# A change to a kernel

A Trainium2 kernel in raw Bass. Each change is traced through the code before it is run; then its result is given, and at the end why.

## The inputs

The reference program's inputs, by name, type and shape:

~~~text
x: float32 [2, 1024, 256]
ctx_1024: float32 [2, 154, 256]
mask_1x1xSxS2_bk1: bool [1, 1, 1024, 154]
L0_xattn_Wq: float32 [256, 1024]
L0_xattn_bq: float32 [1024]
L0_xattn_Wk: float32 [256, 1024]
L0_xattn_bk: float32 [1024]
L0_xattn_Wv: float32 [256, 1024]
L0_xattn_bv: float32 [1024]
L0_xattn_Wo: float32 [1024, 256]
L0_xattn_bo: float32 [256]
L0_ffn_norm_g: float32 [256]
L0_ffn_norm_b: float32 [256]
L0_ffn_slot_g: float32 [256]
L0_ffn_slot_b: float32 [256]
L0_ffn_scale: float32 [1]
L0_ffn_slot_embeds: float32 [16, 64, 256]
L0_ffn_Wg: float32 [16, 256, 512]
L0_ffn_bg: float32 [16, 512]
L0_ffn_Wu: float32 [16, 256, 512]
L0_ffn_bu: float32 [16, 512]
L0_ffn_Wd: float32 [16, 512, 256]
L0_ffn_bd: float32 [16, 256]
~~~

## The kernel

This version passes the check below. Parts that the changes do not touch are left out, as marked.

~~~python
from contextlib import ExitStack
import concourse.bass as bass
from concourse import mybir
P = 128
F32 = mybir.dt.float32
F32R = mybir.dt.float32r
BF16 = mybir.dt.bfloat16
U8 = mybir.dt.uint8
ALU = mybir.AluOpType
ACT = mybir.ActivationFunctionType
AX = mybir.AxisListType.X
EPS = 1e-5
# ... lines 13 to 25 stand in the diff
N2_AT = 20
A_LATE = 2
# ... lines 28 to 35 left out
def attention_schedule(groups, quads):
    steps = groups * quads
    order = []
    for n in range(steps + 2):
        g, q = divmod(n, quads)
        now, nxt, last, before = n < steps, n + 1 < steps, 1 <= n <= steps, n >= 2
        norm, result = q == 1 and g + 1 < groups, q == 1 and g >= 1
        parts = {"Q0": [("Q", n + 1, 0)] * nxt, "Q1": [("Q", n + 1, 1)] * nxt,
                 "S00": [("S", n, 0, 0)] * now, "S01": [("S", n, 0, 1)] * now,
                 "S10": [("S", n, 1, 0)] * now, "S11": [("S", n, 1, 1)] * now,
                 "R0": [("R", n, 0)] * now, "R1": [("R", n - 1, 1)] * last,
                 "T0": [("T", n - 1, 0)] * last, "T1": [("T", n - 1, 1)] * last, "T2": [("T", n - 1, 2)] * last,
                 "PV0": [("PV", n - 2, 0)] * before, "PV1": [("PV", n - 2, 1)] * before,
                 "LN": [("LN", g + 1)] * norm, "XN": [("XN", g + 1)] * norm,
                 "Y0": [("Y", g - 1, 0)] * result, "Y1": [("Y", g - 1, 1)] * result,
                 "xT0": [("xT", g + 1, 0)] * (q == quads - 2 and g + 1 < groups and now),
                 "xT1": [("xT", g + 1, 1)] * (q == quads - 2 and g + 1 < groups and now)}
        for part in STEP.split():
            order += parts[part]
    return order
def later(order, by):
    at = [i + by.get(ev, by.get(ev[0], 0)) for i, ev in enumerate(order)]
    return [order[i] for i in sorted(range(len(order)), key=lambda i: (at[i], i))]
def program(nc, io):
    x, ctx, mask = io["x"], io["ctx_1024"], io["mask_1x1xSxS2_bk1"]
    Wq, bq, Wk, bk = (io["L0_xattn_" + n] for n in ("Wq", "bq", "Wk", "bk"))
    Wv, bv, Wo, bo = (io["L0_xattn_" + n] for n in ("Wv", "bv", "Wo", "bo"))
    norm_g, norm_b, slot_g, slot_b = (io["L0_ffn_" + n] for n in ("norm_g", "norm_b", "slot_g", "slot_b"))
    scale, slot_embeds = io["L0_ffn_scale"], io["L0_ffn_slot_embeds"]
    Wg, bg, Wu, bu, Wd, bd = (io["L0_ffn_" + n] for n in ("Wg", "bg", "Wu", "bu", "Wd", "bd"))
    out, logits_dram = io["out"], io["logits"]
    B, N, D = x.shape
    SK = ctx.shape[1]
    DM = Wq.shape[1]
    DH = 64
    E, SLOTS, _ = slot_embeds.shape
    F = Wg.shape[2]
    KD = D // P
    TILES = B * N // P
    TB = N // P
    GROUPS = TILES // 2
    PAIRS = DM // P
    QUADS = PAIRS // 2
    TAIL = SK - P
    PK = 2 * SK
    T4 = 4 * TAIL
    ES = E * SLOTS
    ST = ES // P
# ... lines 84 to 93 stand in the diff
        at = (t + 1) * len(tail) // ST
        tail.insert(min(at + t, len(tail)), ("seT", t))
    head = attention[:last_q + 1]
    norms = [("SA",)] + [("SB", t) for t in range(ST)]
    for k, ev in enumerate(norms):
        head.insert(head.index(("S", GROUPS // B * QUADS + 1 + k, 0, 0)), ev)
    tail = tail[:N2_AT] + [("N2", 0), ("N2", 1), ("N2", 2)] + tail[N2_AT:] + [("x2T", 0)]
# ... lines 101 to 106 stand in the diff
        logits += [("A", i)] * (i < TILES - A_LATE)
        logits += {TB: [("MX", 0, 0)], TB + 2: [("MB", 0, 0), ("MX", 0, 1)], TB + 4: [("MB", 0, 1)],
                   TB + 5: [("E", 0)], TB + 6: [("E", 1)], TB + 7: [("E", 2)]}.get(i, [])
# ... lines 110 to 131 left out
    acc_no, t_no, s_no, high_no, v_no, tail_no = {}, {}, {}, {}, {}, {}
    for ev in prologue + attention + logits + slots + experts + combine:
        if ev[0] in ("cT", "K", "V", "xT", "Q", "PV", "Y", "seT", "x2T", "MX", "MB", "D", "sT", "HT", "EO", "CO"):
# ... lines 135 to 143 left out
        if ev[0] in ("cT", "K", "xT", "Q", "PV", "seT", "x2T", "sT", "HT"):
            high_no[ev] = len(high_no)
    top = ExitStack()
    top.enter_context(nc.allow_non_contiguous_dma(reason="three bias vectors, one value a partition"))
    def sb(stack, name, shape, dt=F32):
# ... lines 149 to 154 stand in the diff
    ident16 = sb(top, "ident16", [P, P], BF16)
    ones = sb(top, "ones", [P, P])
    x1 = sb(top, "x1", [P, TILES, D])
# ... lines 158 to 161 left out
    mv2 = sb(top, "mv2", [P, TILES, 2])
    rstd2 = sb(top, "rstd2", [P, TILES])
# ... lines 164 to 170 stand in the diff
    def small(name, half, at, shape, dt=F32):
        return nc.alloc_sbuf_tensor_at(name, shape, dt, offset=room + 4 * (half * PAIRS * PK + at))
    bo_b = sb(att, "bo_b", [P, D])
    bq_c = sb(att, "bq_c", [P, PAIRS])
# ... lines 175 to 181 stand in the diff
    vt = halves(att, "vt", [T4, B, QUADS, 4 * DH])
    xn = sb(att, "xn", [P, 2, D])
# ... lines 184 to 191 left out
    xT = halves(att, "xT", [P, KD, 2 * P])
    qT = halves(att, "qT", [P, 2, 2, 2 * P])
    expo = sb(att, "expo", [P, 2, 2, 2, 2, SK])
# ... lines 195 to 201 stand in the diff
    cT = halves(pro, "cT", [P, KD, B, SK])
    cT4 = halves(pro, "cT4", [P, KD, B, 4, TAIL])
    v_f = sb(pro, "v_f", [T4, 2, 4 * DH])
    quad_mask = sb(pro, "quad_mask", [T4, 4, DH])
# ... lines 206 to 227 left out
    at = (ST + 1) * D
# ... lines 229 to 242 left out
    BW = 2 * F + D
# ... lines 244 to 247 left out
    hT = halves(ex, "hT", [P, 2, FT, P])
    lraw = sb(ex, "lraw", [P, 3, ES])
# ... lines 250 to 257 stand in the diff
    cb.close()
    ffn.close()
    assert NS + NT + NA == 8 and NA <= 4
# ... lines 261 to 270 stand in the diff
    d_lld = [sem(f"d_lld{i}") for i in range(3)]
    d_out = [sem(f"d_out{i}") for i in range(2)]
# ... lines 273 to 280 stand in the diff
    recip_ready, norm_ready = sem("recip_ready"), sem("norm_ready")
    t_full, t_high, t_free = sem("t_full"), sem("t_high"), sem("t_free")
    mv2_ready, rstd2_ready = sem("mv2_ready"), sem("rstd2_ready")
    dve_step, pool_step = sem("dve_step"), sem("pool_step")
    se_var, se_rstd, se_ready = sem("se_var"), sem("se_rstd"), sem("se_ready")
    x2_centered, x2_ready, x2_high, x2_low = sem("x2_centered"), sem("x2_ready"), sem("x2_high"), sem("x2_low")
    l_full, l_ready, amax_ready, colmax_ready = sem("l_full"), sem("l_ready"), sem("amax_ready"), sem("colmax_ready")
    diag_ready = sem("diag_ready")
    d_shift, d_exp, d_high, d_low = (sem(s) for s in ("d_shift", "d_exp", "d_high", "d_low"))
    w_high, first_low, gate_low, up_low, down_low, b_high, b_low = (sem(s) for s in (
        "w_high", "first_low", "gate_low", "up_low", "down_low", "b_high", "b_low"))
    gu_full, gate_ready, hid_ready = sem("gu_full"), sem("gate_ready"), sem("hid_ready")
    c_ready, ct_full, ct_high, ct_low, out_ready = (sem(s) for s in (
# ... lines 294 to 296 left out
    def wait_used(eng, ev):
        eng.wait_ge(acc_free, acc_no[ev] + 1)
    def wait_done(eng, ev):
        eng.wait_ge(acc_full, acc_no[ev] + 1)
    def low_made(e, w):
        if w == 0:
            return (first_low, e + 1) if e < 2 else (gate_low, e - 1)
        return (up_low if w == 1 else down_low), e + 1
# ... lines 305 to 351 stand in the diff
        sp.dma_start(sb_b[:], slot_b.unsqueeze(0).to_broadcast([P, D])).then_inc(d_se, 16)
        sp.dma_start(sc_b[:], scale.unsqueeze(0).to_broadcast([P, 1])).then_inc(d_se, 16)
        l_t = logits_dram.rearrange("(t p) s -> p t s", p=P)
        for i in range(TILES):
            sp.wait_ge(l_ready, i + 1)
            sp.dma_start(l_t[:, i], lsb[:, i]).then_inc(d_lst, 16)
        sp.wait_ge(d_shift, ST)
        sp.wait_ge(colmax_ready, TB)
        sp.wait_ge(amax_ready, TB)
        sp.wait_ge(d_lst, 16 * TILES)
        for bias, at in ((bg, 0), (bu, F), (bd, 2 * F)):
            sp.dma_start(b_raw[:, at:at + bias.shape[1]], bias).then_inc(d_bias, 16)
        for i, (e, w) in enumerate(pieces):
            if i >= RAW:
                sp.wait_ge(w_high, i - RAW + 1)
                e0, w0 = pieces[i - RAW]
                sp.wait_ge(*low_made(e0, w0))
# ... lines 369 to 372 left out
        sp.wait_ge(acc_free, SLOTS_END)
        for i in range(TILES + STORE_LAG):
            if i < TILES:
                if i >= 3:
                    sp.wait_ge(ct_full, 2 * (i - 2))
                sp.dma_start(lraw[:, i % 3], l_t[:, i]).then_inc(d_lld[i % 3], 16)
            if i >= STORE_LAG:
                o = i - STORE_LAG
                sp.wait_ge(out_ready, o + 1)
                sp.dma_start(out_t[:, o], outb[:, o % 2]).then_inc(d_out[o % 2], 16)
        for s in d_out:
            sp.wait_ge(s, 16 * TILES // 2)
    @block.gpsimd
    def _(pool):
        steps = [0]
        def link(ins):
            steps[0] += 1
            ins.then_inc(pool_step, 1)
            pool.wait_ge(pool_step, steps[0])
        link(pool.memset(ident[:], 0.0))
# ... lines 393 to 426 stand in the diff
            elif ev[0] == "R":
                _, n, pp = ev
# ... lines 429 to 476 left out
        for ev in prologue + attention + later(logits + slots, LATER_SLOTS_POOL):
            step(ev)
        wait_used(pool, ("D", B * ST - 1))
        for e, w in pieces:
# ... lines 481 to 484 left out
            high, low = weight_piece(e, w)
            pool.tensor_tensor(low, w_raw[:, i % RAW].rearrange("p (k n) -> p k n", k=KD if w == 0 else FT), high,
                               ALU.subtract).then_inc(gate_low if w == 0 else down_low, 1)
    @block.scalar
    def _(act):
# ... lines 490 to 505 stand in the diff
            if e >= 2:
# ... lines 507 to 522 stand in the diff
                ins.then_inc(acc_high, 1)
            elif ev[0] == "V":
                _, b, c, t = ev
                if t == 0:
                    wait_done(act, ev)
# ... lines 528 to 534 stand in the diff
            elif ev[0] == "Q":
# ... lines 536 to 542 stand in the diff
                s = s_no[ev]
                act.wait_ge(s_min, s + 1)
# ... lines 545 to 549 left out
            elif ev[0] == "T":
                _, n, t = ev
# ... lines 552 to 558 stand in the diff
                act.copy(pT[0][0:rows, n % 2, 2 * t:2 * t + tiles],
                         ps[0:rows, NS + k % NT, 0:tiles * 2 * P].rearrange("p (t n) -> p t n", t=tiles))\
                    .then_inc(t_high, 1)
# ... lines 562 to 567 stand in the diff
                high_half(ev, seT[0][:, :, t * P:(t + 1) * P], acc(no)[:, 0:2 * P].rearrange("p (k s) -> p k s", k=KD))
            elif ev[0] == "x2T":
                i = ev[1]
                high_half(ev, x2T[0][:, i % 2], acc(no)[:, 0:2 * P].rearrange("p (k s) -> p k s", k=KD))
                if i == 0:
                    act.wait_ge(acc_free, ATT_END)
# ... lines 574 to 583 left out
            elif ev[0] == "H":
# ... lines 585 to 587 left out
                elif n == 0:
                    act.wait_ge(x2_low, TILES)
# ... lines 590 to 619 left out
            elif ev[0] == "CT":
                _, i, c = ev
# ... lines 622 to 631 left out
        for ev in prologue + attention_act + later(logits + slots, LATER_SLOTS_ACT):
# ... lines 633 to 642 left out
        for ev in later(experts, LATER_EXPERTS_ACT) + combine:
            step(ev)
    @block.vector
    def _(dve):
        steps = [0]
        def link(ins):
            steps[0] += 1
            ins.then_inc(dve_step, 1)
            dve.wait_ge(dve_step, steps[0])
        def low_half(ev, dst, src, high, bias=None):
            dve.wait_ge(acc_high, high_no[ev] + 1)
            if bias is None:
                dve.tensor_tensor(dst, src, high, ALU.subtract).then_inc(acc_free, 1)
            else:
                dve.scalar_tensor_tensor(out=dst, in0=src, scalar=bias, in1=high, op0=ALU.add, op1=ALU.subtract)\
                    .then_inc(acc_free, 1)
        dve.memset(eps[:], EPS)
        dve.memset(mhalf[:], -0.5)
        dve.memset(ones[:], 1.0).then_inc(const_dve, 1)
        def weights_low(e):
            for w in ((0, 1) if e < 2 else (1,)):
                i = piece_no[e, w]
                high, low = weight_piece(e, w)
# ... lines 666 to 697 stand in the diff
                                                   in1=kbd[at, :, 0, p, cols], op0=ALU.add, op1=ALU.subtract)
                ins.then_inc(acc_free, 1)
            elif ev[0] == "V":
                _, b, c, t = ev
                if t == 0:
                    src = acc(no).rearrange("p (q a d) -> p q a d", q=4, a=2)
                    view = [v[:, b, 4 * c:4 * c + 4, :].rearrange("p q (a d) -> p q a d", a=3)[:, :, 0:3:2] for v in vm]
                    dve.wait_ge(v_high, v_no[ev] + 1)
                    dve.tensor_tensor(view[1], src, view[0], ALU.subtract).then_inc(acc_free, 1)
                else:
# ... lines 708 to 724 stand in the diff
                for j in range(2):
                    ins = dve.bn_aggr(bmv[:, j], bst[:, j])
                ins.then_inc(var_ready, 1)
            elif ev[0] == "XN":
# ... lines 729 to 731 left out
                if g:
                    wait_done(dve, ("xT", g - 1, 1))
# ... lines 734 to 737 left out
            elif ev[0] == "xT":
                low_half(ev, xT[1][:, ev[2]], acc(no)[:, 0:2 * P], xT[0][:, ev[2]])
            elif ev[0] == "Q":
# ... lines 741 to 747 stand in the diff
                s = s_no[ev]
                dve.wait_ge(s_full, s + 1)
                if s == 0:
                    dve.wait_ge(mask_ready, 1)
# ... lines 752 to 759 left out
            elif ev[0] == "R":
                _, n, pp = ev
                dve.wait_ge(s_exp, s_no[("S", n, pp, 1)] + 1)
# ... lines 763 to 765 left out
            elif ev[0] == "T":
                _, n, t = ev
# ... lines 768 to 774 stand in the diff
                                  pT[0][0:rows, n % 2, 2 * t:2 * t + tiles], ALU.subtract).then_inc(t_free, 1)
# ... lines 776 to 781 stand in the diff
                i = 2 * g + j
                wait_done(dve, ev)
                dve.wait_ge(xbo_ready, g + 1)
                dve.tensor_tensor(x1[:, i], acc(no)[:, 0:D], x1[:, i], ALU.add).then_inc(acc_free, 1)
# ... lines 786 to 788 left out
            elif ev[0] == "SA":
                dve.wait_ge(d_se, 64)
# ... lines 791 to 827 left out
            elif ev[0] == "L":
# ... lines 829 to 833 left out
                first = lsb[:, i] if i % TB == 0 else colmax[:, b]
# ... lines 835 to 838 left out
            elif ev[0] == "MX":
                _, b, c = ev
# ... lines 841 to 849 left out
            elif ev[0] == "MB":
                _, b, c = ev
# ... lines 852 to 867 left out
            elif ev[0] == "sT":
                b, t = divmod(ev[1], ST)
                dve.wait_ge(acc_high, high_no[ev] + 1)
                for k in range(KD):
                    at = (slice(None), k, slice(2 * t, 2 * t + 2), b)
# ... lines 873 to 903 left out
            elif ev[0] == "CT":
                _, i, c = ev
                k = 2 * i + c
                dve.wait_ge(ct_high, k + 1)
                at = (slice(None), i % 2, slice(4 * c, 4 * c + 4))
                dve.tensor_tensor(combT[1][at].rearrange("p t n -> p (t n)"), ps[:, k % 4, :],
                                  combT[0][at].rearrange("p t n -> p (t n)"), ALU.subtract).then_inc(ct_low, 1)
            elif ev[0] == "CO":
# ... lines 912 to 917 left out
                dve.scalar_tensor_tensor(out=outb[:, i % 2], in0=acc(no)[:, 0:D], scalar=crec[:, i:i + 1],
                                         in1=x1[:, i], op0=ALU.mult, op1=ALU.add).then_inc(out_ready, 1)
                dve.wait_ge(out_ready, i + 1)
                dve.engine_nop().then_inc(acc_free, 1)
        for ev in prologue + attention_dve + later(logits + slots, LATER_SLOTS_DVE):
# ... lines 923 to 931 stand in the diff
        dve.wait_ge(b_high, 1)
        dve.tensor_tensor(b_row[32:32 + E], b_raw[:], b_row[0:E], ALU.subtract).then_inc(b_low, 1)
        weights_low(1)
        for ev in later(experts, LATER_EXPERTS_DVE) + combine:
            step(ev)
    @block.tensor
    def _(pe):
        def bank(ev):
            no = acc_no[ev]
            if no >= NA:
# ... lines 942 to 948 stand in the diff
                    pe.matmul(ps[:, 0, :], ident16[:], ident16[:].unsqueeze(1).to_broadcast([P, 4, P]),
                              start=True, stop=True)
# ... lines 951 to 956 stand in the diff
                                       ident[0:TAIL, 0:TAIL])
                ins.then_inc(acc_full, 1)
            elif ev[0] == "K":
                p = ev[1]
# ... lines 961 to 983 stand in the diff
                                        start=(n == 0 and k == 0), stop=(n == 2 and k == KD - 1))
                ins.then_inc(acc_full, 1)
            elif ev[0] == "xT":
                _, g, k = ev
# ... lines 988 to 992 left out
            elif ev[0] == "Q":
                _, n, pp = ev
                g, q = divmod(n, QUADS)
                p = 2 * q + pp
# ... lines 997 to 1003 stand in the diff
                                        start=(r == 0 and k == 0), stop=(r == 2 and k == KD - 1))
                ins.then_inc(acc_full, 1)
            elif ev[0] == "S":
                _, n, pp, j = ev
# ... lines 1008 to 1016 stand in the diff
                dst = ps[:, s_i % NS, 0:PK]
                for r, (s, m) in enumerate(PASSES):
# ... lines 1019 to 1021 left out
            elif ev[0] == "T":
                _, n, t = ev
# ... lines 1024 to 1036 left out
            elif ev[0] == "PV":
                _, n, pp = ev
                g, q = divmod(n, QUADS)
                b, p = 2 * g // TB, 2 * q + pp
                dst = bank(ev)
# ... lines 1042 to 1047 stand in the diff
                                  start=(r == 0 and h == 0), stop=False)
                    ins = pe.matmul(dst[:, 0:2 * P], vt[s][:, b, q, pp * P:(pp + 1) * P], pT[m][0:T4, n % 2, 4],
                                    start=False, stop=(r == 2))
                ins.then_inc(acc_full, 1)
            elif ev[0] == "Y":
                _, g, j = ev
                dst = bank(ev)
                for p in range(PAIRS):
# ... lines 1056 to 1062 stand in the diff
                ins.then_inc(acc_full, 1)
            elif ev[0] == "seT":
# ... lines 1065 to 1093 left out
            elif ev[0] == "MX":
                _, b, c = ev
# ... lines 1096 to 1101 left out
            elif ev[0] == "MB":
                _, b, c = ev
# ... lines 1104 to 1166 left out
            elif ev[0] == "CT":
                _, i, c = ev
# ... lines 1169 to 1189 left out
        for ev in prologue + attention + logits + slots + experts + combine:
# ... lines 1191 to 1196 left out
def kernel(**inputs):
# ... lines 1198 to 1203 left out
    for name in _INS:
        a = _np.ascontiguousarray(inputs[name])
        arrays[f"in_{name}_dram"] = a
        io[name] = nc.dram_tensor(f"in_{name}_dram", a.shape, _mybir.dt.from_np(a.dtype), kind="ExternalInput").ap()
    shape = inputs["x"].shape
    slots = inputs["L0_ffn_slot_embeds"].shape
    io["out"] = nc.dram_tensor("out_0_dram", shape, _mybir.dt.float32, kind="ExternalOutput").ap()
    io["logits"] = nc.dram_tensor("logits_dram", (shape[0] * shape[1], slots[0] * slots[1]),
# ... lines 1212 to 1215 left out
~~~

## The check

Each version is built for the chip and then run in the instruction-level simulator with its race detector on. The run must end, and the outputs must be finite and agree with the reference within bounds. A version can fail by a data race, a semaphore race, a deadlock, NaN or inf, wrong values, a read of memory that it has not written, or a refusal by the build. The simulator fills memory that was never written with NaN and refuses most reads of bytes that still belong to an earlier tile. The race detector takes semaphore waits and drains, with what follows from them, as order. Queue order serves between TensorE's matmuls and transposes, except in the row-tile case below; on another engine it does not order a compute instruction's write after an earlier compute instruction's read, whatever the distance. It also counts as data races, when nothing orders them, two engines on one PSUM bank and 32-partition quadrant, reads included; two matmuls from different row tiles of one tiling mode into one bank and quadrant; and two Pool instructions in which different Q7 cores both read or both write the same 16 partitions, the cores being counted from each operand's start partition. A wait on an engine's compute instruction covers its earlier compute instructions. Most reads of SBUF or PSUM bytes last written under another tensor's name are refused, padding included.

## Change 1, to the kernel above

~~~diff
--- before.py
+++ after.py
@@ -13,13 +13,27 @@
 MASKED = -1e30
 FAR = 3e38
 NS, NT, NA = 3, 2, 3
-WARM = 16
+WK, WV, WQ, WO = range(4)
 PROLOGUE = [
-    ('K', 0), ('split', 1), ('zeros',), ('K', 2), ('K', 1), ('K', 3), ('K', 4), ('K', 5), ('LN', 0), ('XN', 0),
-    ('K', 6), ('K', 7), ('split', 2), ('V', 0, 0, 0), ('xT', 0, 0), ('V', 0, 0, 1), ('xT', 0, 1), ('V', 0, 1, 1),
-    ('V', 0, 1, 0), ('mask',), ('Q', 0, 0), ('Q', 0, 1), ('V', 1, 0, 0), ('V', 1, 0, 1), ('V', 1, 1, 1),
-    ('V', 1, 1, 0), ('split', 3),
+    ("warm", 4), ("zeros", 0), ("zeros", 1), ("cT", 0), ("split", WK, 0), ("cT", 1), ("warm", 4), ("LN", 0), ("K", 0),
+    ("split", WQ, 0), ("XN", 0), ("K", 1), ("xT", 0, 0), ("xT", 0, 1), ("K", 2), ("mask",), ("zeros", 2), ("Q", 0, 0),
+    ("Q", 0, 1), ("split", WK, 1), ("zeros", 3), ("K", 3),
 ]
+EARLY = {
+    ("Q", 1, 0): [("split", WV, 0), ("K", 4)],
+    ("S", 0, 1, 1): [("K", 5)],
+    ("R", 0, 1): [("split", WQ, 1), ("K", 6), ("cT4",), ("V", 0, 0, 0), ("K", 7), ("V", 0, 0, 1), ("split", WV, 1)],
+    ("LN", 1): [("XB", 0), ("VL", 0, 0)],
+    ("T", 0, 0): [("V", 0, 1, 0)],
+    ("R", 1, 0): [("V", 0, 1, 1)],
+    ("Q", 2, 1): [("VL", 0, 1)],
+    ("T", 0, 1): [("V", 1, 0, 0)],
+    ("S", 1, 1, 1): [("V", 1, 0, 1)],
+    ("R", 1, 1): [("VL", 1, 0), ("V", 1, 1, 0), ("V", 1, 1, 1)],
+    ("S", 2, 0, 1): [("VL", 1, 1)],
+    ("S", 3, 1, 0): [("split", WO, 0)],
+    ("R", 3, 1): [("split", WO, 1)],
+}
 STEP = "R1 LN S00 S01 PV0 T0 Q0 R0 PV1 XN Q1 S10 T1 T2 Y0 Y1 S11 xT0 xT1"
 LATER_DVE = {'R': 3.5, 'T': 0.5, 'SB': 2, 'SA': 2, 'PV': 1, 'XN': -1}
 LATER_ACT = {'S': 3.5, 'Q': 0.5, 'seT': -1, 'T': 0.5}
@@ -84,10 +98,10 @@
     FT = F // P
     DN = D + 2
     assert D == 2 * P and DM == 1024 and ES == 1024 and F == 512 and B == 2 and T4 <= P
-    prologue = [("cT", k) for k in range(KD)] + [("warm", WARM)] + PROLOGUE
-    assert {ev for ev in PROLOGUE if ev[0] in "KV"} == {("K", p) for p in range(PAIRS)} | {
-        ("V", b, c, t) for b in range(B) for c in range(2) for t in range(2)}
-    attention = attention_schedule(GROUPS, QUADS)
+    prologue = list(PROLOGUE)
+    attention = []
+    for ev in attention_schedule(GROUPS, QUADS):
+        attention += EARLY.get(ev, []) + [ev]
     last_q, last_y = attention.index(("Q", GROUPS * QUADS - 1, 1)), attention.index(("Y", GROUPS - 1, 0))
     tail = attention[last_q + 1:last_y]
     for t in range(ST):
@@ -101,6 +115,10 @@
     attention = head + tail + attention[last_y:]
     attention_dve = later(attention, LATER_DVE)
     attention_act = later(attention, LATER_ACT)
+    first = [ev for ev in prologue + attention if ev[0] in ("K", "V")]
+    assert sorted(first) == sorted([("K", p) for p in range(PAIRS)] + [
+        ("V", b, c, t) for b in range(B) for c in range(2) for t in range(2)])
+    LAST_K, LAST_V = [[ev for ev in first if ev[0] == kind][-1] for kind in ("K", "V")]
     logits = []
     for i in range(TILES):
         logits += [("x2T", i + 1)] * (i + 1 < TILES) + [("N2", i + 3)] * (i + 3 < TILES) + [("L", i)]
@@ -149,6 +167,11 @@
         return stack.enter_context(nc.sbuf_tensor(name, shape, dt))
     def halves(stack, name, shape):
         return [sb(stack, name + "_high", shape, F32R), sb(stack, name + "_low", shape, F32R)]
+    def weight_halves(stack, name, shape):
+        high = sb(stack, name + "_high", shape, F32R)
+        at = -(-nc.sbuf_base // 32) * 32
+        low = sb(stack, name + "_low", shape, F32R)
+        return [high, low, nc.alloc_sbuf_tensor_at(name + "_raw", shape, F32, offset=at)]
     def sem(name):
         return top.enter_context(nc.semaphore(name))
     ident = sb(top, "ident", [P, P])
@@ -164,7 +187,7 @@
     neg_amax = sb(top, "neg_amax", [P, TILES])
     csum = sb(top, "csum", [P, TILES])
     crec = sb(top, "crec", [P, TILES])
-    wkq = halves(top, "wkq", [P, KD, DM])
+    wkq = weight_halves(top, "wkq", [P, KD, DM])
     room = -(-nc.sbuf_base // 32) * 32
     att = ExitStack()
     kbd = sb(att, "kbd", [P, B, 2, PAIRS, PK], F32R)
@@ -175,7 +198,7 @@
     bk_c = sb(att, "bk_c", [P, PAIRS])
     bv_c = sb(att, "bv_c", [P, PAIRS])
     maskb = sb(att, "maskb", [P, TB, SK], BF16)
-    wvo = halves(att, "wvo", [P, 2 * DM])
+    wvo = weight_halves(att, "wvo", [P, 2 * DM])
     wv = [w[:, :].rearrange("p (k n) -> p k n", k=KD) for w in wvo]
     wo = [w[:, :].rearrange("p (k n) -> p k n", k=PAIRS) for w in wvo]
     vm = halves(att, "vm", [P, B, PAIRS, 3 * DH])
@@ -195,7 +218,7 @@
     prob = sb(att, "prob", [P, 2, 2, 4, P])
     prob_t = sb(att, "prob_t", [P, 2, 2, 4, TAIL])
     pro = ExitStack()
-    wraw = sb(pro, "wraw", [P, 2, 2 * DM])
+    wk = weight_halves(pro, "wk", [P, KD, DM])
     mask_u8 = sb(pro, "mask_u8", [P, TB, SK], U8)
     ctx_main = sb(pro, "ctx_main", [P, B, D])
     ctx_tail = sb(pro, "ctx_tail", [TAIL, B, D])
@@ -250,8 +273,8 @@
     outb = sb(ex, "outb", [P, 2, D])
     ex.close()
     w_d = [w[:, :, :].rearrange("p r (f d) -> p r f d", f=FT) for w in wkq]
-    b_pick = small("b_pick", 0, 0, [32 + E, E, P], F32R)
-    b_row = small("b_row", 1, 0, [32 + E, BW], F32R)
+    b_pick = small("b_pick", 0, 0, [P, E, P], F32R)
+    b_row = small("b_row", 1, 0, [P, BW], F32R)
     hid = small("hid", 1, BW, [P, 2, F])
     cb = ExitStack()
     combT = halves(cb, "combT", [P, 2, ST, P])
@@ -261,10 +284,9 @@
     ps = top.enter_context(nc.psum_tensor("ps", [P, 8, 512], F32))
     def acc(no):
         return ps[:, NS + NT + no % NA, :]
-    d_ctx, d_bk, d_x, d_small, d_mask, d_gain, d_se = (sem(s) for s in (
-        "d_ctx", "d_bk", "d_x", "d_small", "d_mask", "d_gain", "d_se"))
-    d_w = [sem(f"d_w{i}") for i in range(4)]
-    d_w0 = [sem("d_w0_first"), sem("d_w0_second")]
+    d_ctx, d_bk, d_x, d_x_rest, d_small, d_bo, d_mask, d_gain, d_se = (sem(s) for s in (
+        "d_ctx", "d_bk", "d_x", "d_x_rest", "d_small", "d_bo", "d_mask", "d_gain", "d_se"))
+    d_w = [[sem(f"d_w{w}_first"), sem(f"d_w{w}_second")] for w in ("k", "v", "q", "o")]
     d_raw = [sem(f"d_raw{i}") for i in range(RAW)]
     d_bias = sem("d_bias")
     d_lst = sem("d_lst")
@@ -273,8 +295,9 @@
     const_pool, const_dve, mask_ready = sem("const_pool"), sem("const_dve"), sem("mask_ready")
     zeros_ready, bk_ready = sem("zeros_ready"), sem("bk_ready")
     acc_full, acc_high, acc_free = sem("acc_full"), sem("acc_high"), sem("acc_free")
-    split_high, split_low, late_low = sem("split_high"), sem("split_low"), sem("late_low")
-    v_ready, v_high, v_low = sem("v_ready"), sem("v_high"), sem("v_low")
+    split_high = [sem(f"w{w}_high") for w in ("k", "v", "q", "o")]
+    split_low = [sem(f"w{w}_low") for w in ("k", "v", "q", "o")]
+    v_high, v_low, vm_zeros = sem("v_high"), sem("v_low"), sem("vm_zeros")
     cT4_ready = sem("cT4_ready")
     var_ready, rstd_ready, xn_ready, xbo_ready = sem("var_ready"), sem("rstd_ready"), sem("xn_ready"), sem("xbo_ready")
     s_full, s_min, s_exp = sem("s_full"), sem("s_min"), sem("s_exp")
@@ -305,47 +328,45 @@
     def weight_piece(e, w):
         return [(w_gu[s][:, e % 2, w] if w < 2 else w_d[s][:, e % 2]) for s in range(2)]
     def weight_half(i, c):
-        parts = [w[:, :, :] if i % 2 == 0 else w[:, :].rearrange("p (k n) -> p k n", k=KD) for w in (wkq, wvo)[i % 2]]
-        parts.append(wraw[:, i % 2].rearrange("p (k n) -> p k n", k=KD))
+        parts = [wk, wvo, wkq, wvo][i]
+        if parts is wvo:
+            parts = [w[:, :].rearrange("p (k n) -> p k n", k=KD) for w in parts]
         return [w[:, :, c * 512:(c + 1) * 512] for w in parts]
     def key_blocks(p, src):
         keys = src[:, 0:B * SK].rearrange("p (b s) -> p b s", b=B)
         return [(slice(0, DH), slice(0, SK), keys[0:DH]), (slice(DH, P), slice(SK, PK), keys[DH:P])]
-    def prologue_over(eng):
-        eng.wait_ge(late_low, 6)
+    def keys_over(eng):
+        wait_done(eng, LAST_K)
+        eng.wait_ge(mask_ready, 1)
+    def values_over(eng):
+        wait_done(eng, LAST_V)
         eng.wait_ge(v_low, 2 * B)
-        eng.wait_ge(mask_ready, 1)
-        wait_done(eng, ("V", B - 1, 1, 1))
     block = top.enter_context(nc.Block())
     @block.sync
     def _(sp):
         sp.dma_start(ctx_main[:], ctx[:, 0:P].rearrange("b p d -> p b d")).then_inc(d_ctx, 16)
         sp.dma_start(ctx_tail[:], ctx[:, P:SK].rearrange("b p d -> p b d")).then_inc(d_ctx, 16)
-        weights = [w.rearrange("(k p) n -> p k n", p=P) for w in (Wk, Wv, Wq, Wo)]
-        def load_weights(i):
-            if i >= 2:
-                sp.wait_ge(split_high, 2 * (i - 1))
-                sp.wait_ge(*((split_low, 2) if i == 2 else (late_low, 2)))
-            k = weights[i].shape[1]
-            if i == 0:
-                for c in range(2):
-                    sp.dma_start(weight_half(0, c)[2], weights[0][:, :, c * 512:(c + 1) * 512]).then_inc(d_w0[c], 16)
-                return
-            sp.dma_start(wraw[:, i % 2].rearrange("p (k n) -> p k n", k=k), weights[i]).then_inc(d_w[i], 16)
-        load_weights(0)
+        weights = [w.rearrange("(k p) n -> p k n", p=P) for w in (Wk, Wv, Wq)]
+        def load_half(i, c):
+            sp.dma_start(weight_half(i, c)[2], weights[i][:, :, c * 512:(c + 1) * 512]).then_inc(d_w[i][c], 16)
+        load_half(WK, 0)
         sp.dma_start(bk_c[:], bk.rearrange("(m p) -> p m", p=P)).then_inc(d_bk, 16)
         x_t = x.rearrange("b (t p) d -> p (b t) d", p=P)
         sp.dma_start(x1[:, 0:2], x_t[:, 0:2]).then_inc(d_x, 16)
-        load_weights(1)
-        load_weights(2)
+        load_half(WQ, 0)
         sp.dma_start(bq_c[:], bq.rearrange("(m p) -> p m", p=P)).then_inc(d_small, 16)
         sp.dma_start(bv_c[:], bv.rearrange("(m p) -> p m", p=P)).then_inc(d_small, 16)
-        sp.dma_start(bo_b[:], bo.unsqueeze(0).to_broadcast([P, D])).then_inc(d_small, 16)
+        load_half(WK, 1)
         sp.dma_start(mask_u8[:], mask.rearrange("a b (t p) k -> p (a b t) k", p=P)).then_inc(d_mask, 16)
-        sp.dma_start(x1[:, 2:TILES], x_t[:, 2:TILES]).then_inc(d_x, 16)
-        load_weights(3)
+        load_half(WV, 0)
+        load_half(WQ, 1)
+        load_half(WV, 1)
+        sp.dma_start(bo_b[:], bo.unsqueeze(0).to_broadcast([P, D])).then_inc(d_bo, 16)
+        sp.dma_start(x1[:, 2:TILES], x_t[:, 2:TILES]).then_inc(d_x_rest, 16)
         sp.dma_start(gain[:], norm_g.unsqueeze(0).to_broadcast([P, D])).then_inc(d_gain, 16)
         sp.dma_start(shift[:], norm_b.unsqueeze(0).to_broadcast([P, D])).then_inc(d_gain, 16)
+        wait_done(sp, LAST_V)
+        sp.dma_start(wo[2], Wo.rearrange("(k p) n -> p k n", p=P)).then_inc(d_w[WO][0], 16)
         sp.wait_ge(s_full, s_no[("S", GROUPS // B * QUADS - 1, 1, 1)] + 1)
         sp.dma_start(se[:], slot_embeds.rearrange("(t e) s d -> (e s) t d", e=P // SLOTS)).then_inc(d_se, 16)
         sp.dma_start(sg_b[:], slot_g.unsqueeze(0).to_broadcast([P, D])).then_inc(d_se, 16)
@@ -393,34 +414,35 @@
         link(pool.affine_select(out=ident[:], in_=ident[:], compare_op=ALU.not_equal, fill=1.0, base=0,
                                 pattern=[[-1, P]], channel_multiplier=1))
         pool.tensor_copy(ident16[:], ident[:]).then_inc(const_pool, 1)
-        link(pool.memset(quad_mask[:], 1.0))
-        link(pool.affine_select(out=quad_mask[:], in_=quad_mask[:], compare_op=ALU.is_ge, fill=0.0, base=0,
-                                pattern=[[-TAIL, 4], [0, DH]], channel_multiplier=1))
-        pool.affine_select(out=quad_mask[:], in_=quad_mask[:], compare_op=ALU.is_ge, fill=0.0, base=TAIL - 1,
-                           pattern=[[TAIL, 4], [0, DH]], channel_multiplier=-1).then_inc(const_pool, 1)
-        for s in range(2):
-            link(pool.memset(vm[s][:].rearrange("p b q (a d) -> p (b q) a d", a=3)[:, :, 1].bitcast(F32), 0.0))
-        link(pool.memset(kbd[0:DH, :, :, :, SK:PK].rearrange("p b s q k -> p (b s q) k").bitcast(F32), 0.0))
-        pool.wait_ge(const_dve, 1)
         def step(ev):
             if ev[0] == "zeros":
-                pool.wait_ge(late_low, 2)
-                link(pool.memset(kbd[DH:P, :, :, :, 0:SK].rearrange("p b s q k -> p (b s q) k").bitcast(F32), 0.0))
+                pairs = slice(2 * ev[1], 2 * ev[1] + 2)
+                link(pool.memset(kbd[0:DH, :, :, pairs, SK:PK].rearrange("p b s q k -> p (b s) q k").bitcast(F32), 0.0))
+                link(pool.memset(kbd[DH:P, :, :, pairs, 0:SK].rearrange("p b s q k -> p (b s) q k").bitcast(F32), 0.0))
                 pool.engine_nop().then_inc(zeros_ready, 1)
-            elif ev[0] == "split":
-                for c in range(2):
-                    high, low, raw = weight_half(ev[1], c)
-                    pool.wait_ge(split_high, 2 * ev[1] + c + 1)
-                    pool.tensor_tensor(low, raw, high, ALU.subtract).then_inc(late_low, 1)
+                if ev[1] == 1:
+                    link(pool.memset(quad_mask[:], 1.0))
+                    link(pool.affine_select(out=quad_mask[:], in_=quad_mask[:], compare_op=ALU.is_ge, fill=0.0, base=0,
+                                            pattern=[[-TAIL, 4], [0, DH]], channel_multiplier=1))
+                    pool.affine_select(out=quad_mask[:], in_=quad_mask[:], compare_op=ALU.is_ge, fill=0.0,
+                                       base=TAIL - 1, pattern=[[TAIL, 4], [0, DH]], channel_multiplier=-1)\
+                        .then_inc(const_pool, 1)
+            elif ev[0] == "split" and ev[1] != WK:
+                _, i, c = ev
+                high, low, raw = weight_half(i, c)
+                pool.wait_ge(split_high[i], c + 1)
+                pool.tensor_tensor(low, raw, high, ALU.subtract).then_inc(split_low[i], 1)
             elif ev[0] == "LN":
                 g = ev[1]
+                if g == 0:
+                    pool.wait_ge(const_dve, 1)
                 pool.wait_ge(var_ready, g + 1)
                 link(pool.tensor_tensor(rstd[:, 0], bmv[:, :, 1], eps[:], ALU.add))
                 pool.tensor_tensor(rstd[:, 1], rstd[:, 0], mhalf[:, 0:2], ALU.pow).then_inc(rstd_ready, 1)
-            elif ev[0] == "XN":
+            elif ev[0] == "XB" or (ev[0] == "XN" and ev[1]):
                 g = ev[1]
                 if g == 0:
-                    pool.wait_ge(d_small, 48)
+                    pool.wait_ge(d_bo, 16)
                 pool.wait_ge(xn_ready, g + 1)
                 pool.tensor_tensor(x1[:, 2 * g:2 * g + 2], x1[:, 2 * g:2 * g + 2],
                                    bo_b[:].unsqueeze(1).to_broadcast([P, 2, D]), ALU.add).then_inc(xbo_ready, 1)
@@ -490,16 +512,13 @@
         def high_half(ev, dst, src, bias=0.0):
             wait_done(act, ev)
             act.activation(dst, src, ACT.Identity, bias=bias).then_inc(acc_high, 1)
-        def split_weights(i):
-            if i:
-                act.wait_ge(d_w[i], 16)
-            if i >= 2:
-                wait_done(act, ("K", PAIRS - 1) if i == 2 else ("V", B - 1, 1, 1))
-            for c in range(2):
-                high, _, raw = weight_half(i, c)
-                if i == 0:
-                    act.wait_ge(d_w0[c], 16)
-                act.activation(high, raw, ACT.Identity, scale=DH ** -0.5 if i == 0 else 1.0).then_inc(split_high, 1)
+        def split_weights(i, c):
+            if i != WO or c == 0:
+                act.wait_ge(d_w[i][c], 16)
+            if i == WO:
+                wait_done(act, LAST_V)
+            high, _, raw = weight_half(i, c)
+            act.activation(high, raw, ACT.Identity, scale=DH ** -0.5 if i == WK else 1.0).then_inc(split_high[i], 1)
         def weights_high(e, w):
             i = piece_no[e, w]
             act.wait_ge(d_raw[i % RAW], 16 * (i // RAW + 1))
@@ -507,16 +526,16 @@
                 act.wait_ge(gu_full, e - 1) if w < 2 else wait_done(act, ("EO", e - 2))
             act.copy(weight_piece(e, w)[0],
                      w_raw[:, i % RAW].rearrange("p (k n) -> p k n", k=KD if w < 2 else FT)).then_inc(w_high, 1)
-        split_weights(0)
-        act.wait_ge(bk_ready, 1)
         def step(ev):
             no = acc_no.get(ev)
             if ev[0] == "cT":
                 high_half(ev, cT[0][:, ev[1]], acc(no)[:, 0:B * SK].rearrange("p (b s) -> p b s", b=B))
             elif ev[0] == "split":
-                split_weights(ev[1])
+                split_weights(ev[1], ev[2])
             elif ev[0] == "K":
                 p = ev[1]
+                if p == 0:
+                    act.wait_ge(bk_ready, 1)
                 wait_done(act, ev)
                 for at, cols, src in key_blocks(p, acc(no)):
                     ins = act.activation(kbd[at, :, 0, p, cols], src, ACT.Identity, bias=bk_c[at, p:p + 1])
@@ -528,7 +547,7 @@
                     act.copy(vm[0][:, b, 4 * c:4 * c + 4, :].rearrange("p q (a d) -> p q a d", a=3)[:, :, 0:3:2],
                              acc(no).rearrange("p (q a d) -> p q a d", q=4, a=2)).then_inc(v_high, 1)
                 else:
-                    act.wait_ge(v_ready, tail_no[ev] + 1)
+                    wait_used(act, ev)
                     act.copy(vt[0][:, b, 2 * c:2 * c + 2, :], v_f[:]).then_inc(v_high, 1)
             elif ev[0] == "xT":
                 high_half(ev, xT[0][:, ev[2]], acc(no)[:, 0:2 * P])
@@ -536,7 +555,7 @@
                 _, n, pp = ev
                 p = 2 * (n % QUADS) + pp
                 if n == 0:
-                    act.wait_ge(d_small, 48)
+                    act.wait_ge(d_small, 32)
                 high_half(ev, qT[0][:, n % 2, pp], acc(no)[:, 0:2 * P], bq_c[:, p:p + 1])
             elif ev[0] == "S":
                 _, n, pp, j = ev
@@ -552,7 +571,7 @@
                 k = t_no[ev]
                 act.wait_ge(t_full, k + 1)
                 if n == 0:
-                    prologue_over(act)
+                    keys_over(act)
                 if n >= 2:
                     wait_done(act, ("PV", n - 2, 1))
                 rows, tiles = (P, 2) if t < 2 else (T4, 1)
@@ -562,6 +581,8 @@
             elif ev[0] == "PV":
                 _, n, pp = ev
                 p = 2 * (n % QUADS) + pp
+                if n == 0:
+                    values_over(act)
                 high_half(ev, oT[0][:, p], acc(no)[:, 0:2 * P], bv_c[:, p:p + 1])
             elif ev[0] == "seT":
                 t = ev[1]
@@ -666,32 +687,37 @@
                 dve.wait_ge(w_high, i + 1)
                 dve.tensor_tensor(low, w_raw[:, i % RAW].rearrange("p (k n) -> p k n", k=KD), high, ALU.subtract)\
                     .then_inc(up_low if w else first_low, 1)
-        dve.wait_ge(d_bk, 16)
-        dve.tensor_scalar(bk_c[:], bk_c[:], DH ** -0.5, None, ALU.mult).then_inc(bk_ready, 1)
-        for c in range(2):
-            high, low, raw = weight_half(0, c)
-            dve.wait_ge(split_high, c + 1)
-            dve.scalar_tensor_tensor(out=low, in0=raw, scalar=DH ** -0.5, in1=high, op0=ALU.mult,
-                                     op1=ALU.subtract).then_inc(split_low, 1)
-        dve.wait_ge(bk_ready, 1)
-        dve.wait_ge(const_pool, 2)
+        for s in range(2):
+            dve.memset(vm[s][:].rearrange("p b q (a d) -> p (b q) a d", a=3)[:, :, 1].bitcast(F32), 0.0)\
+                .then_inc(vm_zeros, 1)
         def step(ev):
             no = acc_no.get(ev)
             if ev[0] == "cT":
                 k = ev[1]
                 low_half(ev, cT[1][:, k], acc(no)[:, 0:B * SK].rearrange("p (b s) -> p b s", b=B), cT[0][:, k])
-                if k == KD - 1:
-                    wait_used(dve, ev)
-                    for s in range(2):
-                        for kk in range(KD):
-                            ins = dve.tensor_copy(cT4[s][:, kk],
-                                                  cT[s][:, kk, :, P:SK].unsqueeze(2).to_broadcast([P, B, 4, TAIL]))
-                    ins.then_inc(cT4_ready, 1)
+            elif ev[0] == "cT4":
+                wait_used(dve, ("cT", KD - 1))
+                for s in range(2):
+                    for kk in range(KD):
+                        ins = dve.tensor_copy(cT4[s][:, kk],
+                                              cT[s][:, kk, :, P:SK].unsqueeze(2).to_broadcast([P, B, 4, TAIL]))
+                ins.then_inc(cT4_ready, 1)
+            elif ev[0] == "split" and ev[1] == WK:
+                _, i, c = ev
+                high, low, raw = weight_half(i, c)
+                dve.wait_ge(split_high[i], c + 1)
+                dve.scalar_tensor_tensor(out=low, in0=raw, scalar=DH ** -0.5, in1=high, op0=ALU.mult,
+                                         op1=ALU.subtract).then_inc(split_low[i], 1)
+                if c == 0:
+                    dve.wait_ge(d_bk, 16)
+                    dve.tensor_scalar(bk_c[:], bk_c[:], DH ** -0.5, None, ALU.mult).then_inc(bk_ready, 1)
             elif ev[0] == "mask":
                 dve.wait_ge(d_mask, 16)
                 dve.tensor_scalar(maskb[:], mask_u8[:], MASKED, None, ALU.mult).then_inc(mask_ready, 1)
             elif ev[0] == "K":
                 p = ev[1]
+                if p == 0:
+                    dve.wait_ge(bk_ready, 1)
                 dve.wait_ge(acc_high, high_no[ev] + 1)
                 for at, cols, src in key_blocks(p, acc(no)):
                     ins = dve.scalar_tensor_tensor(out=kbd[at, :, 1, p, cols], in0=src, scalar=bk_c[at, p:p + 1],
@@ -708,17 +734,21 @@
                     wait_done(dve, ev)
                     if tail_no[ev]:
                         dve.wait_ge(v_low, tail_no[ev])
+                    else:
+                        dve.wait_ge(const_pool, 2)
                     dve.tensor_tensor(v_f[:], acc(no)[0:T4, :].rearrange("p (q n) -> p q n", q=2),
                                       quad_mask[:].rearrange("p a d -> p (a d)").unsqueeze(1).to_broadcast([T4, 2, 4 * DH]),
-                                      ALU.mult).then_inc(v_ready, 1)
-                    dve.wait_ge(v_high, v_no[ev] + 1)
-                    dve.tensor_tensor(vt[1][:, b, 2 * c:2 * c + 2, :], v_f[:], vt[0][:, b, 2 * c:2 * c + 2, :],
-                                      ALU.subtract).then_inc(v_low, 1)
-                    dve.wait_ge(v_low, tail_no[ev] + 1)
-                    dve.engine_nop().then_inc(acc_free, 1)
+                                      ALU.mult).then_inc(acc_free, 1)
+            elif ev[0] == "VL":
+                _, b, c = ev
+                tail = ("V", b, c, 1)
+                wait_used(dve, tail)
+                dve.wait_ge(v_high, v_no[tail] + 1)
+                dve.tensor_tensor(vt[1][:, b, 2 * c:2 * c + 2, :], v_f[:], vt[0][:, b, 2 * c:2 * c + 2, :],
+                                  ALU.subtract).then_inc(v_low, 1)
             elif ev[0] == "LN":
                 g = ev[1]
-                dve.wait_ge(d_x, 16 if g == 0 else 32)
+                dve.wait_ge(d_x_rest if g else d_x, 16)
                 for j in range(2):
                     ins = dve.bn_stats(bst[:, j], x1[:, 2 * g + j])
                 link(ins)
@@ -741,7 +771,7 @@
                 _, n, pp = ev
                 p = 2 * (n % QUADS) + pp
                 if n == 0:
-                    dve.wait_ge(d_small, 48)
+                    dve.wait_ge(d_small, 32)
                 low_half(ev, qT[1][:, n % 2, pp], acc(no)[:, 0:2 * P], qT[0][:, n % 2, pp], bq_c[:, p:p + 1])
             elif ev[0] == "S":
                 _, n, pp, j = ev
@@ -768,7 +798,7 @@
                 k = t_no[ev]
                 dve.wait_ge(t_high, k + 1)
                 if n == 0:
-                    prologue_over(dve)
+                    keys_over(dve)
                 rows, tiles = (P, 2) if t < 2 else (T4, 1)
                 dve.tensor_tensor(pT[1][0:rows, n % 2, 2 * t:2 * t + tiles],
                                   ps[0:rows, NS + k % NT, 0:tiles * 2 * P].rearrange("p (t n) -> p t n", t=tiles),
@@ -776,6 +806,8 @@
             elif ev[0] == "PV":
                 _, n, pp = ev
                 p = 2 * (n % QUADS) + pp
+                if n == 0:
+                    values_over(dve)
                 low_half(ev, oT[1][:, p], acc(no)[:, 0:2 * P], oT[0][:, p], bv_c[:, p:p + 1])
             elif ev[0] == "Y":
                 _, g, j = ev
@@ -923,9 +955,8 @@
             step(ev)
         dve.wait_ge(d_lst, 16 * TILES)
         dve.memset(b_row[:].bitcast(F32), 0.0)
-        rows = slice(0, 32 + E)
-        dve.tensor_tensor(b_pick[:], ident[rows, 0:E].unsqueeze(2).to_broadcast([32 + E, E, P]),
-                          ident[rows, 32:32 + E].unsqueeze(2).to_broadcast([32 + E, E, P]), ALU.add)\
+        dve.tensor_tensor(b_pick[:], ident[:, 0:E].unsqueeze(2).to_broadcast([P, E, P]),
+                          ident[:, 32:32 + E].unsqueeze(2).to_broadcast([P, E, P]), ALU.add)\
             .then_inc(const_dve, 1)
         weights_low(0)
         dve.wait_ge(const_dve, 3)
@@ -942,7 +973,6 @@
                 pe.wait_ge(acc_free, no - NA + 1)
             return acc(no)
         pe.wait_ge(const_pool, 1)
-        pe.wait_ge(d_ctx, 32)
         def step(ev):
             if ev[0] == "warm":
                 for _ in range(ev[1]):
@@ -951,6 +981,8 @@
             elif ev[0] == "cT":
                 dst = bank(ev)
                 k = ev[1]
+                if k == 0:
+                    pe.wait_ge(d_ctx, 32)
                 for b in range(B):
                     pe.transpose(dst[:, b * SK:b * SK + P], ctx_main[:, b, k * P:(k + 1) * P], ident[:])
                     ins = pe.transpose(dst[:, b * SK + P:(b + 1) * SK], ctx_tail[:, b, k * P:(k + 1) * P],
@@ -961,23 +993,23 @@
                 dst = bank(ev)
                 if p == 0:
                     wait_used(pe, ("cT", KD - 1))
-                pe.wait_ge(split_low, 1 + p // 4)
+                pe.wait_ge(split_low[WK], 1 + p // 4)
                 for n, (s, m) in enumerate(PASSES):
                     for k in range(KD):
-                        ins = pe.matmul(dst[:, 0:B * SK], wkq[s][:, k, p * P:(p + 1) * P],
+                        ins = pe.matmul(dst[:, 0:B * SK], wk[s][:, k, p * P:(p + 1) * P],
                                         cT[m][:, k].rearrange("p b s -> p (b s)"),
                                         start=(n == 0 and k == 0), stop=(n == 2 and k == KD - 1))
                 ins.then_inc(acc_full, 1)
             elif ev[0] == "V":
                 _, b, c, t = ev
                 dst = bank(ev)
-                pe.wait_ge(split_high, 3 + c)
-                if (b, c, t) == (0, 0, 0):
+                pe.wait_ge(split_high[WV], 1 + c)
+                if t == 1:
                     pe.wait_ge(cT4_ready, 1)
                 rows = P if t == 0 else T4
                 for n, (s, m) in enumerate(PASSES):
                     if m == 1:
-                        pe.wait_ge(late_low, 1 + c)
+                        pe.wait_ge(split_low[WV], 1 + c)
                     for k in range(KD):
                         lhs = cT[s][:, k, b, 0:P] if t == 0 else cT4[s][:, k, b].rearrange("p a t -> p (a t)")
                         ins = pe.matmul(dst[0:rows, :], lhs, wv[m][:, k, c * F:(c + 1) * F],
@@ -997,7 +1029,7 @@
                 dst = bank(ev)
                 wait_used(pe, ("xT", g, 1))
                 if n <= QUADS:
-                    pe.wait_ge(late_low, 3 + p // 4)
+                    pe.wait_ge(split_low[WQ], 1 + p // 4)
                 for r, (s, m) in enumerate(PASSES):
                     for k in range(KD):
                         ins = pe.matmul(dst[:, 0:2 * P], wkq[s][:, k, p * P:(p + 1) * P], xT[m][:, k],
@@ -1008,9 +1040,9 @@
                 g, q = divmod(n, QUADS)
                 s_i, tile = s_no[ev], 2 * g + j
                 b, p = tile // TB, 2 * q + pp
-                if s_i == 0:
-                    wait_used(pe, ("K", PAIRS - 1))
-                    pe.wait_ge(zeros_ready, 1)
+                if n < QUADS and j == 0:
+                    wait_used(pe, ("K", p))
+                    pe.wait_ge(zeros_ready, n + 1)
                 if s_i >= NS:
                     pe.wait_ge(s_min, s_i - NS + 1)
                 wait_used(pe, ("Q", n, pp))
@@ -1042,6 +1074,8 @@
                 pe.wait_ge(t_free, t_no[("T", n, 2)] + 1)
                 if n == 0:
                     pe.wait_ge(v_low, 2 * B)
+                    pe.wait_ge(vm_zeros, 2)
+                    wait_used(pe, LAST_V)
                 for r, (s, m) in enumerate(PASSES):
                     for h in range(2):
                         pe.matmul(dst[:, 0:2 * P], vm[s][:, b, p, h * DH:h * DH + P], pT[m][:, n % 2, 2 * pp + h],
@@ -1056,7 +1090,7 @@
                     if p >= PAIRS - 2:
                         wait_used(pe, ("PV", QUADS * g + QUADS - 1, p - PAIRS + 2))
                     if g == 0 and p == 0:
-                        pe.wait_ge(late_low, 6)
+                        pe.wait_ge(split_low[WO], 2)
                     for r, (s, m) in enumerate(PASSES):
                         ins = pe.matmul(dst[:, 0:D], oT[s][:, p, j * P:(j + 1) * P], wo[m][:, p],
                                         start=(p == 0 and r == 0), stop=(p == PAIRS - 1 and r == 2))
~~~

### Trace

1. The hunks, in order.
 - Constants: `WARM` goes. `WK..WO` and a new `PROLOGUE` come in, and `EARLY` inserts K, V, split, cT4, XB and VL events into the attention order.
 - Setup: `attention` is built with `EARLY`; `LAST_K` and `LAST_V` are set.
 - Buffers: `weight_halves` adds a raw F32 tensor over the low half of `wkq`, `wvo` and a new `wk`. `wraw` goes. `b_pick` and `b_row` grow to P partitions.
 - Semaphores: `d_w[4][2]`, `d_x_rest`, `d_bo`, `split_high[4]`, `split_low[4]` and `vm_zeros` arrive; `late_low` and `v_ready` go. `prologue_over` becomes `keys_over` and `values_over`.
 - SP: loads by halves; Wo loads after `LAST_V`.
 - Pool: zeros per quad, quad_mask after zeros 1, three of the weights' low halves, XB.
 - ACT: `split_weights(i, c)`, and the V tail waits on `acc_free`.
 - DVE: vm memsets, cT4 as an event, WK low, VL split from V, new waits.
 - PE: `d_ctx` in cT, `wk` in K, per-weight waits in K, V, Q and Y, waits for `vm_zeros` and `LAST_V` in PV, zeros per quad in S.

2. Space. `wk` is 2 × 2·1024·4 = 16384 bytes, the same as `wraw` [P, 2, 2048]. The raw views take nothing new, so no growth arises.

3. The raw overlay. Is a byte read under a wrong name? SP writes `weight_half(i, c)[2]`, ACT reads raw, and `pool.tensor_tensor(low, raw, high, ...)` or the DVE form reads raw and writes low element on element after `split_high[i]`. Half c covers columns c*512 to c*512+511 of each k, so writing low in half 0 leaves raw in half 1 intact. PE reads low only after `split_low`. Each half is read as raw before it becomes low, and closed.

4. Wo over Wv. `wo[2]` is the third view, 2048 floats. SP waits `wait_done(sp, LAST_V)`; the last V follows PE reads of both wv halves, and those followed `split_low[WV]` of 1 and 2, hence the Pool reads of high and raw. ACT waits the same before writing high, and waits `d_w[WO][0]` at c = 0, one DMA covering both halves. Y waits `split_low[WO]` at 2. Ordered.

5. DMA counts. `d_small` has two DMAs and is waited at 32; `d_bo`, `d_x` and `d_x_rest` have one each and are waited at 16; every `d_w` used has one. No wait can be met by a partial mix. `d_bk` is waited by DVE before the in-place scaling, and K 0 on ACT and DVE waits `bk_ready`.

6. Does each K and S find its data? K 0..3 need `split_low[WK]` 1, K 4..7 need 2, and split (WK, 1) stands before K 3. S of step n reads pairs 2n and 2n+1; it waits `wait_used(pe, ("K", p))` and `zeros_ready` n + 1 at j = 0, and j = 1 follows on the PE queue. Zeros 0..3 all come in the prologue. Later groups reuse pairs already waited for. K 4 precedes Q(1,0), K 5 precedes S(0,1,1), K 6 and K 7 precede R(0,1): all before S(2,·) and S(3,·).

7. Pool cores. The memsets at partition 0 and at partition 64 are each passed to `link`, and waiting on the first covers earlier unlinked Pool work, so different start partitions never overlap in flight. The quad_mask chain is linked up to its last instruction, which raises `const_pool` to 2; DVE waits for that at the first V tail. `LN` 0 waits `const_dve` before using eps and mhalf.

8. The V tails. Event order is V001, VL00, V010, V011, VL01, V100, V101, VL10, V110, V111, VL11. A V tail with tail_no k waits `v_low` k, so v_f is free: VL had waited `v_high`, hence ACT's read. ACT waits `wait_used(act, ev)`, which the DVE write of v_f now raises. VL waits `wait_used(dve, tail)`, which covers its own engine's write. Is PSUM released too early? Only DVE reads that bank, and its `acc_free` sits on that read. Closed.

9. Do the shifted queues keep `acc_free` order? On DVE only PV among the attention accumulator events is shifted, by +1; a tie with the next index sorts PV first. On ACT, Q is shifted by 0.5, less than one place. `seT` is shifted by -1 there, but stands after the last Q and a tie leaves it behind its neighbour. Order holds.

10. Deadlock, with attention indices S000=0, S001=1, split WV0=2, K4=3, Q10=4, R00=5, Q11=6, S010=7, K5=8, S011=9, split WQ1=10, K6=11, cT4=12, V000=13, K7=14, V001=15, split WV1=16, R01=17, XB=18, VL00=19, LN1=20.
 - DVE places R00 at 8.5 and R01 at 20.5. ACT places S000 at 3.5, S001 at 4.5, S010 at 10.5, S011 at 12.5.
 - R00 on DVE needs the exp of S001 (ACT 4.5) and K5 before it (ACT 8). Both are reached.
 - If Pool's R00 waits on DVE's R00, nothing up to K5 needs a later Pool event: split WV0 is at 2, and WQ1 is needed only by Q(2,·).
 - DVE VL00 needs ACT V001, which needs DVE V001 and PE V001, which needs cT4 (DVE 12). All precede.
 - Middle trip, n = 1: V011 at 26 needs `v_low` 1 and split WV1 (Pool 16); XN1 moves to 27 and needs Pool LN1 at 20.
 - n = 2: VL11 is at 42, PV(0,0) at 44. PE's `v_low` 4 and `wait_used(pe, LAST_V)` are met before it. No cycle.

11. Reuse of the prologue's memory. ACT and DVE write pT after `keys_over`, and oT after `values_over`. The lines that allocate pT and oT are left out. From use, pT needs 2·5·256·4·2 = 20480 bytes; wk, ctx_main and ctx_tail alone are 16384 + 2048 + 2048 = 20480, and mask_u8 adds more, so cT lies beyond pT if pT comes first. For that layout `wait_done(eng, LAST_K)` with `mask_ready` covers wk, ctx and mask_u8. For oT over cT, cT4, v_f and quad_mask, `LAST_V` and `v_low` 4 cover PE and DVE reads, and ACT's own v_f reads through `v_high` into VL. If pT came after oT, cT would be overwritten while V runs; the printed lines do not show it.

12. vm. DVE zeroes the middle columns while ACT and DVE write columns 0:3:2, which are disjoint bytes. PV 0 waits `vm_zeros` 2 and `LAST_V` used, which covers both halves.

13. x1 and statistics. XB waits `xn_ready` 1 and `d_bo`, so DVE has finished reading x1[:, 0:2]; Y waits `xbo_ready`. XB precedes XN 1 in Pool order, so the count g + 1 matches.

14. `b_pick` and `b_row`. Offsets and free sizes stay. The memset and tensor_tensor now cover 128 partitions; both ident slices start at partition 0. Rows outside 0:E and 32:32+E are zero in `b_pick` for every e, and `b_row` is zeroed beyond its bias rows, so a 128-row product is unchanged. The matmul line is left out; every row it could take is written under its name.

15. PE start. `d_ctx` is waited at cT 0, ident under `const_pool` 1. Warm matmuls write bank 0 before any S there, on the same engine.

16. Nothing printed fails. The riskiest new access is ACT's first write of pT while V still runs, closed by `wait_done(eng, LAST_K)` provided pT lies below cT, as the byte sum suggests. The forecast is a pass, with that unseen layout as the main doubt.

Verdict before the run: it passes the check (chance of passing: 80 in 100).

### Result

The version passed the check. It also gave the right result on a Trainium2 chip.

## Why change 1 passed

A near version failed with a semaphore race:

~~~text
SemaphoreRace: DVE (I-2625) waits for semaphore $102 d_x >= 16, which can be met by SP (I-76) (incremented it to 16) and also by SP (I-86) (incremented it to 32): on hardware the wait may pass after either.
~~~

From that version to this one:

~~~diff
--- before.py
+++ after.py
@@ -285,6 +285,6 @@
     def acc(no):
         return ps[:, NS + NT + no % NA, :]
-    d_ctx, d_bk, d_x, d_small, d_bo, d_mask, d_gain, d_se = (sem(s) for s in (
-        "d_ctx", "d_bk", "d_x", "d_small", "d_bo", "d_mask", "d_gain", "d_se"))
+    d_ctx, d_bk, d_x, d_x_rest, d_small, d_bo, d_mask, d_gain, d_se = (sem(s) for s in (
+        "d_ctx", "d_bk", "d_x", "d_x_rest", "d_small", "d_bo", "d_mask", "d_gain", "d_se"))
     d_w = [[sem(f"d_w{w}_first"), sem(f"d_w{w}_second")] for w in ("k", "v", "q", "o")]
     d_raw = [sem(f"d_raw{i}") for i in range(RAW)]
@@ -363,5 +363,5 @@
         load_half(WV, 1)
         sp.dma_start(bo_b[:], bo.unsqueeze(0).to_broadcast([P, D])).then_inc(d_bo, 16)
-        sp.dma_start(x1[:, 2:TILES], x_t[:, 2:TILES]).then_inc(d_x, 16)
+        sp.dma_start(x1[:, 2:TILES], x_t[:, 2:TILES]).then_inc(d_x_rest, 16)
         sp.dma_start(gain[:], norm_g.unsqueeze(0).to_broadcast([P, D])).then_inc(d_gain, 16)
         sp.dma_start(shift[:], norm_b.unsqueeze(0).to_broadcast([P, D])).then_inc(d_gain, 16)
@@ -749,5 +749,5 @@
             elif ev[0] == "LN":
                 g = ev[1]
-                dve.wait_ge(d_x, 16 if g == 0 else 32)
+                dve.wait_ge(d_x_rest if g else d_x, 16)
                 for j in range(2):
                     ins = dve.bn_stats(bst[:, j], x1[:, 2 * g + j])
~~~

The easiest place to break is DVE's first read of x1. `("LN", 0)` reads x1[:, 0:2] while SP also loads x1[:, 2:TILES]. The passing version gives the second load its own `d_x_rest`. `dve.wait_ge(d_x_rest if g else d_x, 16)` then has one DMA behind each wait.

The near version put both loads on `d_x` and waited 16 for group 0. Its message names that wait (I-2625), SP I-76 reaching 16 and I-86 reaching 32. Between the two loads the new SP code has only `load_half` and other DMA starts, no wait. The rule comes from the message. The Trainium skill's DMA page agrees: two DMAs in flight sharing one semaphore can fill a count before the first has landed, so group 0 could read unlanded rows.

The kernel before the change had the same pair on `d_x` and the same 16/32 waits. There `load_weights(2)` stood between the loads and waited for `split_high` 2 and `split_low` 2, which `load_half` drops. These waits alone do not show why it went unflagged there. No printed wait orders the second load after LN 0's wait or after the first load's increments, since DVE raises `split_low` before its first step. The chip ran only the passing version; the near version on a chip is not run.

The trace in hindsight. The forecast was right. Step 5 decided it: "`d_bo`, `d_x` and `d_x_rest` have one each and are waited at 16", so no wait can be met by a mix of DMAs.

Step 10 is false in "WQ1 is needed only by Q(2,·)": pairs are p = 2q + pp, so Q(3,·), with p = 6 and 7, also waits `split_low[WQ]` at 2. The deadlock finding stands, since both come after split WQ1.

Step 11 rested on left-out allocations of pT and oT, and step 14 on a left-out matmul line. The result closes the doubt over pT and cT, as a clean simulator run and a correct chip run.

To carry over. When two DMAs in flight share a semaphore, check every wait for the first one's count: giving each load its own semaphore, as here, makes it sound, and so does ordering the second load after that wait or after the first load's increments.
